# Router-weight transpose packed into one matmul, and the output transpose and residual add moved one expert step later in the MoE phase

A Trainium2 kernel in raw Bass, reviewed for correctness before it was run.

## The reference

~~~python
import numpy as np
import jax
import jax.numpy as jnp
def _softmax(x, axis=-1):
    return jax.nn.softmax(x, axis=axis)
def _gelu(x):
    return jax.nn.gelu(x, approximate=True)
def _silu(x):
    return jax.nn.silu(x)
def _sigmoid(x):
    return jax.nn.sigmoid(x)
def _layernorm(x, axis=-1, eps=1e-05):
    m = jnp.mean(x, axis=axis, keepdims=True)
    v = jnp.var(x, axis=axis, keepdims=True)
    return (x - m) / jnp.sqrt(v + eps)
def _scatter_add(tgt, idx, src, axis=0):
    return tgt.at[idx].add(src)
def _segment_sum(src, seg, n):
    return jax.ops.segment_sum(src, seg, n)
kernel_name = 'mk_adaln_d1_jaxref_r8_563a82'
def setup_inputs(seed: int=0):
    np.random.seed(seed)
    _w = jnp.asarray
    def _L0_attn_setup():
        import jax, jax.numpy as jnp
        import numpy as np
        D_HEAD = 64
        MASK_FILL = -1000000.0
        key = jax.random.key(seed)
        ks = jax.random.split(key, 5)
        batch, seq, d_model, n_heads, d_head = (4, 256, 128, 16, D_HEAD)
        bound_qkv = float(np.sqrt(6.0 / (d_model + n_heads * d_head)))
        bound_out = float(np.sqrt(6.0 / (d_head + n_heads * d_model)))
        return {'resid': jax.random.normal(ks[0], (batch, seq, d_model), dtype=jnp.float32), 'W_Q': jax.random.uniform(ks[1], (d_model, n_heads, d_head), jnp.float32, -bound_qkv, bound_qkv), 'W_K': jax.random.uniform(ks[2], (d_model, n_heads, d_head), jnp.float32, -bound_qkv, bound_qkv), 'W_V': jax.random.uniform(ks[3], (d_model, n_heads, d_head), jnp.float32, -bound_qkv, bound_qkv), 'W_out': jax.random.uniform(ks[4], (d_head, n_heads, d_model), jnp.float32, -bound_out, bound_out), 'b_out': jnp.zeros((d_model,), dtype=jnp.float32)}
    _L0_attn_in = _L0_attn_setup()
    def _L0_ffn_setup():
        import jax, jax.numpy as jnp
        import numpy as np
        from jax import lax
        D = 128
        H = 512
        E = 8
        TOPK = 2
        key = jax.random.key(seed)
        ks = jax.random.split(key, 7)
        s = 0.02
        return {'x': jax.random.normal(ks[0], (2, 256, D), dtype=jnp.float32), 'W1': jax.random.normal(ks[1], (E, D, H), dtype=jnp.float32) * s, 'b1': jnp.zeros((E, H), dtype=jnp.float32), 'W2': jax.random.normal(ks[2], (E, H, D), dtype=jnp.float32) * s, 'b2': jnp.zeros((E, D), dtype=jnp.float32), 'Wr': jax.random.normal(ks[3], (D, E), dtype=jnp.float32) * s, 'br': jnp.zeros((E,), dtype=jnp.float32)}
    _L0_ffn_in = _L0_ffn_setup()
    _L0_c = _w((lambda *s: np.random.randn(*s).astype(np.float32) * 0.05)(16, 128))
    _L0_wmod = _w((lambda *s: np.random.randn(*s).astype(np.float32) * 0.05)(128, 6 * 128) * 128 ** (-0.5))
    _d = {'L0_attn_resid': _L0_attn_in['resid'], 'L0_attn_W_Q': _L0_attn_in['W_Q'], 'L0_attn_W_K': _L0_attn_in['W_K'], 'L0_attn_W_V': _L0_attn_in['W_V'], 'L0_attn_W_out': _L0_attn_in['W_out'], 'L0_attn_b_out': _L0_attn_in['b_out'], 'L0_ffn_W1': _L0_ffn_in['W1'], 'L0_ffn_b1': _L0_ffn_in['b1'], 'L0_ffn_W2': _L0_ffn_in['W2'], 'L0_ffn_b2': _L0_ffn_in['b2'], 'L0_ffn_Wr': _L0_ffn_in['Wr'], 'L0_ffn_br': _L0_ffn_in['br'], 'L0_c': _L0_c, 'L0_wmod': _L0_wmod}
    _x0 = _d['L0_attn_resid']
    _d['L0_attn_resid'] = jax.random.normal(jax.random.fold_in(jax.random.key(seed), 1), (16, 512, 128), dtype=_x0.dtype)
    del _x0
    return _d
def reference(L0_attn_resid, L0_attn_W_Q, L0_attn_W_K, L0_attn_W_V, L0_attn_W_out, L0_attn_b_out, L0_ffn_W1, L0_ffn_b1, L0_ffn_W2, L0_ffn_b2, L0_ffn_Wr, L0_ffn_br, L0_c, L0_wmod):
    def _L0_attn_ref(resid, W_Q, W_K, W_V, W_out, b_out):
        import jax, jax.numpy as jnp
        import numpy as np
        D_HEAD = 64
        MASK_FILL = -1000000.0
        seq = resid.shape[1]
        d_head = W_Q.shape[-1]
        q = jnp.einsum('bsd,dhk->bshk', resid, W_Q)
        k = jnp.einsum('bsd,dhk->bshk', resid, W_K)
        v = jnp.einsum('bsd,dhk->bshk', resid, W_V)
        scores = jnp.einsum('bqhk,bkhd->bhqd', q, k.astype(q.dtype)) if False else jnp.einsum('bqhc,bshc->bhqs', q, k)
        scores = scores / jnp.sqrt(jnp.asarray(d_head, dtype=scores.dtype))
        causal_mask = jnp.triu(jnp.ones((seq, seq), dtype=bool), k=1)
        scores = jnp.where(causal_mask, MASK_FILL, scores)
        probs = jax.nn.softmax(scores, axis=-1)
        z = jnp.einsum('bhqs,bshc->bqhc', probs, v)
        out = jnp.einsum('bqhc,chd->bqd', z, W_out) + b_out
        return out
    def _L0_ffn_ref(x, W1, b1, W2, b2, Wr, br):
        import jax, jax.numpy as jnp
        import numpy as np
        from jax import lax
        D = 128
        H = 512
        E = 8
        TOPK = 2
        B, S, _ = x.shape
        xf = x.reshape(-1, D)
        logits = xf @ Wr + br
        topv, _ = lax.top_k(logits, TOPK)
        thresh = topv[:, TOPK - 1:TOPK]
        masked = jnp.where(logits >= thresh, logits, -jnp.inf)
        weights = jax.nn.softmax(masked, axis=-1)
        h = jax.nn.gelu(jnp.einsum('td,edh->eth', xf, W1) + b1[:, None, :], approximate=False)
        expert_out = jnp.einsum('eth,ehd->etd', h, W2) + b2[:, None, :]
        out = jnp.einsum('etd,te->td', expert_out, weights)
        return out.reshape(B, S, D)
    x = L0_attn_resid
    mod = (_silu(L0_c) @ L0_wmod).reshape(L0_c.shape[0], 6, 1, -1)
    sa, ca, ga, sb, cb, gb = (mod[:, 0], mod[:, 1], mod[:, 2], mod[:, 3], mod[:, 4], mod[:, 5])
    ga = (2 * (ga >= 0) - 1) * jnp.maximum(jnp.abs(ga), 0.25)
    gb = (2 * (gb >= 0) - 1) * jnp.maximum(jnp.abs(gb), 0.25)
    h = _layernorm(x, axis=-1) * (1 + ca) + sa
    x = x + ga * _L0_attn_ref(h, L0_attn_W_Q, L0_attn_W_K, L0_attn_W_V, L0_attn_W_out, L0_attn_b_out)
    h = _layernorm(x, axis=-1) * (1 + cb) + sb
    x = x + gb * _L0_ffn_ref(h, L0_ffn_W1, L0_ffn_b1, L0_ffn_W2, L0_ffn_b2, L0_ffn_Wr, L0_ffn_br)
    return x
_drawn_inputs = setup_inputs
def setup_inputs(seed=0):
    import zlib
    import numpy as np
    out = dict(_drawn_inputs(seed))
    spreads = {'L0_attn_b_out': (0.0, 0.338),
     'L0_ffn_b1': (0.0, 0.8),
     'L0_ffn_b2': (0.0, 0.487),
     'L0_ffn_br': (0.0, 0.46)}
    factors = {'L0_attn_W_Q': 8.0,
     'L0_attn_W_K': 8.0,
     'L0_attn_W_V': 4.134,
     'L0_attn_W_out': 4.081,
     'L0_ffn_W1': 5.97,
     'L0_ffn_W2': 5.39,
     'L0_ffn_Wr': 3.655}
    for name, (base, spread) in spreads.items():
        noise = np.random.default_rng([zlib.crc32(name.encode()), seed]).standard_normal(out[name].shape)
        drawn = base * np.exp(spread * noise) if base else spread * noise
        out[name] = jnp.asarray(drawn.astype(out[name].dtype))
    for name, factor in factors.items():
        out[name] = (out[name] * factor).astype(out[name].dtype)
    return out
~~~

## The kernel before

This version passed the check below.

Parts that the change does not touch are left out, as marked.

~~~python
from contextlib import ExitStack
import concourse.bass as bass
from concourse import mybir
F32 = mybir.dt.float32
F32R = mybir.dt.float32r
ALU = mybir.AluOpType
ACT = mybir.ActivationFunctionType
AX = mybir.AxisListType
ds = bass.ds
P = 128
EPS = 1e-5
NEG = -1e30
BIG = 3e38
GATE_MIN = 0.25
ROW_ORDER = [3, 2, 0, 1]
UNITS = [[3], [2, 0], [1]]
ROW_AT = {3: 0, 2: 512, 0: 896, 1: 1024}
ROW_IN_BANK = {3: 0, 2: 0, 0: 384, 1: 0}
HEAD_COLS = 1280
V_CHUNKS = [[1, 2], [3], [], [4, 5], [6], [7], [], [8]]
V_CHUNKS_FIRST = [[0, 1], [2, 3], [], [4, 5], [6], [7], [], [8]]
def chunks(p, first, last):
    now = (V_CHUNKS_FIRST if first else V_CHUNKS)[p]
    return [] if last and p == 7 else now
KEY_AT = {0: 0, 1: 512, 3: 896, 2: 1024}
def masked_at(h, u):
    return (3 * h, 4 + 2 * h, 1 + h)[u]
def adaln_moe_kernel(nc, resid, W_Q, W_K, W_V, W_out, b_out, W1, b1, W2, b2, Wr, br, c_in, wmod, out):
    B, S, D = resid.shape
    NH, DH = W_Q.shape[1], W_Q.shape[2]
    E, _, H = W1.shape
    NT = S // P
    NP = NH // 2
    HC = H // P
    QK = NH * DH
    SCALE = float(DH) ** -0.5
    assert D == P and S == 512 and DH == 64 and NP == 8 and E == 8 and HC == 4 and B >= 3
    with ExitStack() as ctx:
        def sb(name, shape, dt=F32, at=ctx):
            return at.enter_context(nc.sbuf_tensor(name, shape, dt))
        def sem(name):
            return ctx.enter_context(nc.semaphore(name))
        banks = ctx.enter_context(nc.psum_tensor("banks", [P, 8, 512], F32))
# ... lines 44 to 46 left out
        T_BANK = [g_bank, s_banks[0], s_banks[1], z_bank, g_bank]
        S_BANK = [s_banks[0:2], s_banks[2:4], [z_bank, g_bank]]
# ... lines 49 to 83 left out
        with ExitStack() as pa:
# ... lines 85 to 108 left out
            with ExitStack() as ps:
# ... lines 110 to 139 left out
                with nc.Block() as block:
# ... lines 141 to 150 left out
                    def _(pool):
# ... lines 152 to 160 left out
                        pool.dma_start(bo_col[:, :], b_out.rearrange("(d o) -> d o", o=1)).then_inc(load_kept, 16)
                        pool.dma_start(br_b[:, :], br.partition_broadcast(P)).then_inc(load_kept, 16)
                        pool.dma_start(wr_sb[:, :], Wr).then_inc(load_kept, 16)
                        wo_v = W_out.rearrange("c (n two) d -> two c n d", two=2)
                        for half in range(2):
                            pool.dma_start(raw_wo[half * DH:(half + 1) * DH, :].rearrange("p (n d) -> p n d", n=NP),
                                           wo_v[half]).then_inc(load_w[3], 16)
                        pool.wait_ge(load_kept, 48)
                    @block.tensor
                    def _(pe):
# ... lines 171 to 173 left out
                        pe.transpose(g_bank[:, B:B + E * HC], b1_rows, ident[0:E * HC, 0:E * HC])
                        pe.transpose(g_bank[:, 64:64 + E], b2_rows, ident[0:E, 0:E]).then_inc(cols_ps, 1)
                        pe.wait_ge(silu_ok, 1)
                        pe.wait_ge(load_mod, 16)
                        for j in range(6):
                            mm = pe.matmul(s_banks[0][:, j * B:(j + 1) * B], wmod_sb[:, j * D:(j + 1) * D], silu_c,
                                           start=True, stop=True)
                        mm.then_inc(mod_ps, 1)
                    @block.scalar
                    def _(act):
                        act.wait_ge(cols_ok, 3)
                        act.activation(e_c, c_cols, ACT.Exp, scale=-1.0).then_inc(exp_c, 1)
                        for (hi, lo), raw, load, n in zip(flat_w, raw_w + [raw_wo], load_w, (1, 1, 1, 2)):
                            act.wait_ge(load, 16 * n)
                            act.activation(hi, raw, ACT.Copy).then_inc(w_rounded, 1)
                    @block.vector
                    def _(dve):
# ... lines 191 to 201 left out
                        link(dve.reciprocal(sig_c, e1_c))
                        dve.tensor_tensor(silu_c, c_cols, sig_c, ALU.mult).then_inc(silu_ok, 1)
                        dve.wait_ge(mod_ps, 1)
                        link(dve.tensor_copy(mod_cols[:, :, :].rearrange("p j b -> p (j b)"), s_banks[0][:, 0:6 * B]))
                        for j in (1, 4):
                            link(dve.tensor_scalar(mod_cols[:, j, :], mod_cols[:, j, :], 1.0, None, ALU.add))
                        for g, j in enumerate((2, 5)):
# ... lines 209 to 212 left out
                            dve.scalar_tensor_tensor(out=gate_cols[:, g, :], in0=mag, scalar=GATE_MIN, in1=sign,
                                                     op0=ALU.max, op1=ALU.mult).then_inc(gates_ok, 1)
                        dve.wait_ge(gates_ok, 1)
                        dve.wait_ge(load_kept, 48)
# ... lines 217 to 252 left out
            with nc.Block() as block:
                @block.sync
                def _(sp):
                    def body(b, first, last):
                        if not last:
                            sp.wait_ge(x_in, 16 * b + 16)
                            sp.dma_start(x_all[:, ds((b + 1) * NT, NT), :],
                                         resid[ds(b + 1, 1)].rearrange("b (t p) d -> p (b t) d", p=P))\
                                .then_inc(x_in, 16)
                    batches(sp, body)
                @block.gpsimd
                def _(pool):
                    def inv_std(b):
                        wait_alone(pool, ln_mv, NT * b + NT)
                        pool.tensor_scalar(var_eps[:, :], meanvar[:, :, 1], EPS, 1.0, ALU.add, ALU.mult)\
                            .then_inc(ln_eps, 1)
                        pool.wait_ge(ln_eps, b + 1)
                        pool.tensor_tensor(rstd[:, :], var_eps[:, :], neg_half[:, :], ALU.pow).then_inc(ln_rstd, 1)
                    inv_std(0)
                    def body(b, first, last):
                        for p in range(NP):
                            if p == 2 and not last:
                                inv_std(b + 1)
                            wait_alone(pool, rden, pair(1, b, p) + 1)
                            for h in range(2):
                                for r in ROW_ORDER:
# ... lines 279 to 285 left out
                def _(pe):
# ... lines 287 to 302 left out
                    def h_transposes(b):
                        pe.wait_ge(ln_xn, NT * b + NT)
                        for t in range(NT):
                            mm = pe.transpose(s_banks[3][:, t * P:(t + 1) * P], xn[:, t, :], ident[:, :])
                        mm.then_inc(lnT_ps, 1)
                    def scores(b, p, u, begin, young):
                        if u == 0:
# ... lines 310 to 319 left out
                        for r in UNITS[u]:
# ... lines 321 to 323 left out
                            for q, k, start, stop in ((q_hi2, k_hi2, True, False), (q_lo2, k_hi2, False, False),
                                                      (q_hi2, k_lo2, False, True)):
                                for h in range(2):
                                    own = slice(h * DH, (h + 1) * DH)
                                    mm = pe.matmul(S_BANK[u][h][:, at:at + n], q[own, p % 2, rows],
                                                   k[own, p % 2, 0:n], start=start, stop=stop)
                        mm.then_inc(s_ps, 1)
                    T_UNITS = [[(0, 0, r, r * P) for r in range(4)],
                               [(0, 1, r, (r - 1) * P) for r in range(1, 4)] + [(0, 3, 3, 384)],
# ... lines 333 to 335 left out
                    def transposes(b, p, u, begin, step=None):
# ... lines 337 to 346 left out
                        for h, c, r, at in T_UNITS[u]:
                            src = ROW_AT[r] + c * P
                            mm = pe.transpose(T_BANK[u][:, at:at + P], probs[:, p % 2, h, src:src + P], ident[:, :])
                        mm.then_inc(t_ps, 1)
                    def weigh_values(b, p, step=None):
                        if step is not None:
# ... lines 353 to 356 left out
                        for c in range(NT):
                            for h in range(2):
                                n = S - c * P
                                hc = (2 * p + h) * DH
                                mm = pe.matmul(z_bank[h * DH:(h + 1) * DH, c * P:S], v_sb[:, c, hc:hc + DH],
                                               probs_T[:, h, KEY_AT[c]:KEY_AT[c] + n], start=(c == 0), stop=(c == NT - 1))
                        mm.then_inc(z_ps, 1)
                    def values(b, p, n, i):
                        t, half = i % 4, (i // 4) % 2
# ... lines 366 to 371 left out
                    def project_out(b, half, masked):
                        pe.wait_ge(z_done, pair(1, b, 4 * half + 4))
                        pe.wait_ge(s_masked, masked)
                        for p in range(4 * half, 4 * half + 4):
# ... lines 376 to 378 left out
                            mm = pe.matmul(s_banks[3], wo[0][:, p, :], z_lo[:, p, :], start=False, stop=end)
                        mm.then_inc(o_ps, 1)
                    def attention_T(b, masked):
                        pe.wait_ge(o_gated, b + 1)
                        if masked is not None:
                            pe.wait_ge(s_masked, masked)
                        for t in range(NT):
                            mm = pe.transpose(s_banks[3][:, t * P:(t + 1) * P], attn_T[:, t * P:(t + 1) * P], ident[:, :])
                        mm.then_inc(oT_ps, 1)
                    def body(b, first, last):
                        if first:
# ... lines 390 to 448 left out
                def _(act):
                    def h_evac(b):
# ... lines 451 to 453 left out
                        act.activation(hf[:, :], s_banks[3], ACT.Identity, bias=mod_cols[:, 0, ds(b, 1)],
                                       scale=mod_cols[:, 1, ds(b, 1)]).then_inc(h_full, 1)
                    def round_q(b, p, reused):
                        act.wait_ge(qk_ps, pair(2, b, p) + 1)
                        if reused:
                            act.wait_ge(s_ps, pair(3, b, p) - 3)
                        act.activation(q_hi2[:, p % 2, :], q_bank, ACT.Copy).then_inc(q_hi, 1)
                    def round_k(b, p):
                        act.wait_ge(qk_ps, pair(2, b, p) + 2)
                        act.activation(k_hi2[:, p % 2, :], k_bank, ACT.Copy).then_inc(k_hi, 1)
                    def evac_T(b, p, u, begin):
                        act.wait_ge(t_ps, pair(5, b, p) + u + 1)
                        if not begin:
                            act.wait_ge(z_ps, pair(1, b, p))
                        act.activation(probs_T[:, u // 2, 512:1024], T_BANK[u], ACT.Copy).then_inc(t_act, 1)
                    def exponentials(b, p, h, u, rows=None):
                        for i, r in enumerate(UNITS[u]):
# ... lines 471 to 477 left out
                    def round_h(b):
                        act.wait_ge(h_full, b + 1)
                        if not isinstance(b, int) or b > 0:
                            act.wait_ge(qk_ps, pair(2, b, 0))
                        act.activation(h_hi[:, :], hf[:, :], ACT.Copy).then_inc(h_rounded, 1)
                    def round_z(b, p):
                        act.wait_ge(z_ps, pair(1, b, p) + 1)
                        act.activation(z_hi[:, p, :], z_bank, ACT.Copy).then_inc(z_rounded, 1)
                    def half_out(b):
                        act.wait_ge(o_ps, 2 * b + 1)
                        if not isinstance(b, int) or b > 0:
                            act.wait_ge(o_gated, b)
                        act.activation(o_part[:, :], s_banks[3], ACT.Identity, bias=bo_gated[:, ds(b, 1)],
                                       scale=gate_cols[:, 0, ds(b, 1)]).then_inc(o_half, 1)
                    def values_out(b, n, i):
                        cols = slice((i // 4) % 2 * 512, (i // 4) % 2 * 512 + 512)
                        act.wait_ge(v_ps, 8 * b + i + 1)
                        act.activation(v_sb[:, i % 4, cols], s_banks[2 + n], ACT.Copy).then_inc(v_done, 1)
                    h_evac(0)
                    round_h(0)
# ... lines 498 to 538 left out
                def _(dve):
# ... lines 540 to 593 left out
                    def gate_attention(b):
# ... lines 595 to 598 left out
                        dve.scalar_tensor_tensor(out=attn_T[:, :], in0=s_banks[3], scalar=gate_cols[:, 0, ds(b, 1)],
                                                 in1=o_part[:, :], op0=ALU.mult, op1=ALU.add).then_inc(o_gated, 1)
                    def add_attention(b):
                        dve.wait_ge(oT_ps, b + 1)
# ... lines 603 to 657 left out
        with ExitStack() as pb:
            def sbb(name, shape, dt=F32):
                return sb(name, shape, dt, pb)
            h2_hi = sbb("h2_hi", [P, S], F32R)
            h2_lo = sbb("h2_lo", [P, S], F32R)
            w1_hi = sbb("w1_hi", [P, E, H], F32R)
            w1_lo = sbb("w1_lo", [P, E, H], F32R)
            w2_hi = sbb("w2_hi", [P, E, HC, D], F32R)
            w2_lo = sbb("w2_lo", [P, E, HC, D], F32R)
            hidden = sbb("hidden", [P, 2, HC, S])
            hid_hi = sbb("hid_hi", [P, 2, HC, S], F32R)
            hid_lo = sbb("hid_lo", [P, 2, HC, S], F32R)
            w_raw = sbb("w_raw", [P, E, H])
            assert H == S and E == 2 * HC and HC * D == H
            logits = sbb("logits", [P, NT, E])
            top = sbb("top", [P, NT, E])
            chosen = sbb("chosen", [P, NT, E])
            shifted = sbb("shifted", [P, NT, E])
            expd = sbb("expd", [P, NT, E])
            kept = sbb("kept", [P, NT, E])
            w_now = sbb("w_now", [P, NT, P])
            w_sum = sbb("w_sum", [P, NT])
            w_rsum = sbb("w_rsum", [P, NT])
            w_T = sbb("w_T", [E, S])
            w_rows = sbb("w_rows", [P, E, S])
            w_kept = nc.dram_tensor("w_kept", [B, E, S], F32)
            y_w = sbb("y_w", [P, S])
            acc = sbb("acc", [P, S])
            acc_gated = sbb("acc_gated", [P, S])
            y_result = sbb("y_result", [P, NT, D])
            y_banks = [banks[:, 4, :], banks[:, 5, :]]
            hT_bank, wT_bank, out_bank = banks[:, 6, :], banks[:, 6, :], banks[:, 6, :]
            logit_bank = banks[:, 7, 0:NT * E]
            def tile_of(x, b, t):
                return x[:, ds(b * NT + t, 1), :].rearrange("p a d -> p (a d)")
            def w_parts(layer, e):
                if layer == 1:
                    return w1_hi[:, e, :], w1_lo[:, e, :]
                return tuple(w[:, e, :, :].rearrange("p c d -> p (c d)") for w in (w2_hi, w2_lo))
            def raw_of(layer, e):
                return hidden[:, 1, e, :] if layer == 2 and e < HC else w_raw[:, e, :]
            def expert(b, e):
                return E * b + e
            load_w = [[sem(f"load_w{layer}_{e}") for e in range(E)] for layer in (1, 2)]
            w_hi_ok, w_split_ok, w_now_clear = sem("w_hi_ok"), sem("w_split_ok"), sem("w_now_clear")
            r_stat, r_mv, r_eps, r_rstd, r_xn = (sem(f"r_{n}") for n in ("stat", "mv", "eps", "rstd", "xn"))
            r_T_ps, r_full, r_hi, r_lo = (sem(f"r_{n}") for n in ("T_ps", "full", "hi", "lo"))
            r_logit_ps, r_shift, r_exp, r_w, r_wT_ps, r_wT = (
                sem(f"r_{n}") for n in ("logit_ps", "shift", "exp", "w", "wT_ps", "wT"))
            w_written = sem("w_written")
            w_laid = [sem(f"w_laid_{e}") for e in range(E)]
            r_chain = sem("r_chain")
            hid_ps, hid, hid_hi_act, hid_hi_dve, hid_lo_ok = (
                sem(n) for n in ("hid_ps", "hid", "hid_hi_act", "hid_hi_dve", "hid_lo_ok"))
            y_ps, y_weighted, y_summed, y_gated, out_ps = (
                sem(n) for n in ("y_ps", "y_weighted", "y_summed", "y_gated", "out_ps"))
            y_out, stored = sem("y_out"), sem("stored")
            with nc.Block() as block:
                @block.tensor
                def _(pe):
                    def norm_T(b):
                        pe.wait_ge(r_xn, NT * b + NT)
                        for t in range(NT):
                            mm = pe.transpose(hT_bank[:, t * P:(t + 1) * P], xn[:, t, :], ident[:, :])
                        mm.then_inc(r_T_ps, 1)
                    def router_logits(b):
                        pe.wait_ge(r_full, b + 1)
                        for t in range(NT):
                            mm = pe.matmul(logit_bank[:, t * E:(t + 1) * E], hf[:, t * P:(t + 1) * P],
                                           wr_sb[:, :], start=True, stop=True)
                        mm.then_inc(r_logit_ps, 1)
                    def weights_T(b):
                        pe.wait_ge(r_w, b + 1)
                        for t in range(NT):
                            mm = pe.transpose(wT_bank[:, t * P:(t + 1) * P], w_now[:, t, :], ident[:, :])
                        mm.then_inc(r_wT_ps, 1)
                    def first_layer(b, e, begin):
                        if e == 0:
                            pe.wait_ge(r_lo, b + 1)
                        for c in range(HC):
                            if not begin:
                                pe.wait_ge(hid, HC * expert(b, e - 1) + c + 1)
                            cols = slice(c * P, (c + 1) * P)
                            pe.matmul(banks[:, c, :], w1_hi[:, e, cols], h2_hi[:, :], start=True, stop=False)
                            pe.matmul(banks[:, c, :], w1_lo[:, e, cols], h2_hi[:, :], start=False, stop=False)
                            pe.matmul(banks[:, c, :], w1_hi[:, e, cols], h2_lo[:, :], start=False, stop=True)\
                                .then_inc(hid_ps, 1)
                    def second_layer(b, e, young):
                        y_bank = y_banks[e % 2]
                        if not young:
                            pe.wait_ge(y_weighted, expert(b, e) - 1)
                        for c in range(HC):
# ... lines 750 to 753 left out
                            mm = pe.matmul(y_bank, w2_hi[:, e, c, :], lo, start=False, stop=(c == HC - 1))
                        mm.then_inc(y_ps, 1)
                    def sum_T(b):
                        pe.wait_ge(y_gated, b + 1)
                        for t in range(NT):
                            mm = pe.transpose(out_bank[:, t * P:(t + 1) * P], acc_gated[:, t * P:(t + 1) * P],
                                              ident[:, :])
                        mm.then_inc(out_ps, 1)
                    def body(b, first, last):
                        for e in range(E):
                            if first:
                                pe.wait_ge(w_split_ok, e + 1)
                            first_layer(b, e, first and e == 0)
                            if e == 0 and first:
                                weights_T(0)
                            if first and e > 0:
                                pe.wait_ge(w_split_ok, E + e)
                            if e > 0:
                                second_layer(b, e - 1, first and e < 3)
                            elif not first:
                                second_layer(b - 1, E - 1, False)
                            if e == 1 and not first:
                                sum_T(b - 1)
                            if not last and e == 3:
                                norm_T(b + 1)
                            if not last and e == 4:
                                router_logits(b + 1)
                            if not last and e == 6:
                                weights_T(b + 1)
                            if first and e == E - 1:
                                pe.wait_ge(w_split_ok, 2 * E)
                    norm_T(0)
                    router_logits(0)
                    batches(pe, body)
                    second_layer(B - 1, E - 1, False)
                    sum_T(B - 1)
                @block.gpsimd
                def _(pool):
                    def inv_std(b):
                        wait_alone(pool, r_mv, NT * b + NT)
                        pool.tensor_scalar(var_eps[:, :], meanvar[:, :, 1], EPS, 1.0, ALU.add, ALU.mult).then_inc(r_eps, 1)
                        pool.wait_ge(r_eps, b + 1)
                        pool.tensor_tensor(rstd[:, :], var_eps[:, :], neg_half[:, :], ALU.pow).then_inc(r_rstd, 1)
                    def summed(b, e):
                        return (E - 1) * b + e
                    def add_expert(b, e):
                        wait_alone(pool, y_weighted, expert(b, e) + 1)
                        if e > 1:
                            wait_alone(pool, y_summed, summed(b, e - 1))
                        pool.tensor_tensor(acc[:, :], acc[:, :], y_w[:, :], ALU.add).then_inc(y_summed, 1)
                    def body(b, first, last):
                        if not first:
                            add_expert(b - 1, E - 1)
                        if not last:
                            inv_std(b + 1)
                        for e in range(1, E - 1):
                            add_expert(b, e)
                    inv_std(0)
                    pool.memset(w_now[:, :, :], 0.0).then_inc(w_now_clear, 1)
                    batches(pool, body)
                    add_expert(B - 1, E - 1)
                @block.scalar
                def _(act):
                    def h_evac(b):
                        act.wait_ge(r_T_ps, b + 1)
                        if not isinstance(b, int) or b > 0:
                            act.wait_ge(r_lo, b)
                        act.activation(hf[:, :], hT_bank, ACT.Identity, bias=mod_cols[:, 3, ds(b, 1)],
                                       scale=mod_cols[:, 4, ds(b, 1)]).then_inc(r_full, 1)
                    def logit_exp(b):
                        act.wait_ge(r_shift, b + 1)
                        act.activation(expd[:, :, :], shifted[:, :, :], ACT.Exp).then_inc(r_exp, 1)
                    def round_h(b):
                        act.wait_ge(r_full, b + 1)
                        if not isinstance(b, int) or b > 0:
                            act.wait_ge(hid_ps, HC * expert(b, 0))
                        act.activation(h2_hi[:, :], hf[:, :], ACT.Copy).then_inc(r_hi, 1)
                    def weights_out(b):
                        act.wait_ge(r_wT_ps, b + 1)
                        if not isinstance(b, int) or b > 0:
                            act.wait_ge(w_written, 16 * b)
                        act.activation(w_T[:, :], wT_bank[0:E, :], ACT.Copy).then_inc(r_wT, 1)
                    def gate_sum(b):
                        act.wait_ge(y_summed, (E - 1) * (b + 1))
                        if not isinstance(b, int) or b > 0:
                            act.wait_ge(out_ps, b)
                        act.activation(acc_gated[:, :], acc[:, :], ACT.Identity,
                                       scale=gate_cols[:, 1, ds(b, 1)]).then_inc(y_gated, 1)
                    def round_w(layer, e):
                        act.wait_ge(load_w[layer - 1][e], 16)
                        act.activation(w_parts(layer, e)[0], raw_of(layer, e), ACT.Copy).then_inc(w_hi_ok, 1)
                    def hidden_chunk(b, e, c, young):
                        act.wait_ge(hid_ps, HC * expert(b, e) + c + 1)
                        if not young:
                            act.wait_ge(hid_lo_ok, HC * expert(b, e - 2) + c + 1)
                        act.activation(hidden[:, e % 2, c, :], banks[:, c, :], ACT.Gelu,
                                       bias=b1_cols[:, e * HC + c:e * HC + c + 1]).then_inc(hid, 1)
                    def round_chunk(b, e, c, young):
                        act.wait_ge(hid, HC * expert(b, e) + c + 1)
                        if not young:
                            act.wait_ge(y_ps, expert(b, e - 1))
                        act.activation(hid_hi[:, e % 2, c, :], hidden[:, e % 2, c, :], ACT.Copy).then_inc(hid_hi_act, 1)
                    def body(b, first, last):
                        for e in range(E):
                            young = first and e < 2
                            if first and e == 1:
                                for other in range(HC):
                                    round_w(2, other)
                                act.wait_ge(w_split_ok, E + HC)
                            if first and HC <= e + 2 < E:
                                round_w(2, e + 2)
# ... lines 865 to 890 left out
                def _(dve):
                    CHAIN = 5 + NT
# ... lines 893 to 904 left out
                    def norm_rows(b):
                        dve.wait_ge(r_rstd, b + 1)
                        for t in range(NT):
                            dve.tensor_scalar(xn[:, t, :], tile_of(x_all, b, t), meanvar[:, t, 0:1], rstd[:, t:t + 1],
                                              ALU.subtract, ALU.mult).then_inc(r_xn, 1)
                    def rest_h(b):
                        dve.wait_ge(r_hi, b + 1)
# ... lines 912 to 914 left out
                        dve.wait_ge(r_logit_ps, b + 1)
                        link(b, dve.tensor_tensor(logits[:, :, :], logit_bank.rearrange("p (t e) -> p t e", t=NT),
                                                  br_b[:, :].unsqueeze(1).broadcast_to([P, NT, E]), ALU.add))
                        for t in range(NT):
                            link(b, dve.max(out=top[:, t, :], in_=logits[:, t, :]))
                        dve.tensor_tensor(shifted[:, :, :], logits[:, :, :],
                                          top[:, :, 0:1].broadcast_to([P, NT, E]), ALU.subtract).then_inc(r_shift, 1)
                        link(b, dve.tensor_tensor(chosen[:, :, :], logits[:, :, :],
                                                  top[:, :, 1:2].broadcast_to([P, NT, E]), ALU.is_ge))
                    def weights(b):
                        dve.wait_ge(r_exp, b + 1)
                        link(b, dve.tensor_tensor(kept[:, :, :], expd[:, :, :], chosen[:, :, :], ALU.mult))
                        link(b, dve.tensor_reduce(w_sum[:, :], kept[:, :, :], AX.X, ALU.add))
                        link(b, dve.reciprocal(w_rsum[:, :], w_sum[:, :]))
                        rsum = w_rsum[:, :].unsqueeze(2).broadcast_to([P, NT, E])
                        if isinstance(b, int) and b == 0:
                            dve.wait_ge(w_now_clear, 1)
                        dve.tensor_tensor(w_now[:, :, 0:E], kept[:, :, :], rsum, ALU.mult).then_inc(r_w, 1)
                        assert links[0] == CHAIN
                    def split_w(i, layer, e):
                        hi, lo = w_parts(layer, e)
                        dve.wait_ge(w_hi_ok, i + 1)
                        dve.tensor_tensor(lo, raw_of(layer, e), hi.bitcast(F32), ALU.subtract).then_inc(w_split_ok, 1)
                    def rest_chunk(b, e, c, young):
                        hi, full = hid_hi[:, e % 2, c, :], hidden[:, e % 2, c, :]
                        if c < 2:
                            dve.wait_ge(hid_hi_act, 2 * expert(b, e) + c + 1)
                        else:
                            dve.wait_ge(hid, HC * expert(b, e) + c + 1)
                            if not young:
                                dve.wait_ge(y_ps, expert(b, e - 1))
                            dve.tensor_copy(hi, full).then_inc(hid_hi_dve, 1)
                            dve.wait_ge(hid_hi_dve, 2 * expert(b, e) + c - 1)
                        dve.tensor_tensor(hid_lo[:, e % 2, c, :], full, hi.bitcast(F32), ALU.subtract)\
                            .then_inc(hid_lo_ok, 1)
                    def weigh_expert(b, e, begin):
# ... lines 951 to 956 left out
                        dve.scalar_tensor_tensor(out=acc[:, :] if e == 0 else y_w[:, :], in0=y_banks[e % 2],
                                                 scalar=b2_cols[:, e:e + 1], in1=w_rows[:, e, :],
                                                 op0=ALU.add, op1=ALU.mult).then_inc(y_weighted, 1)
                    def finish(b, begin):
                        dve.wait_ge(out_ps, b + 1)
                        if not begin:
                            dve.wait_ge(stored, 16 * b)
                        dve.tensor_tensor(y_result[:, :, :], out_bank.rearrange("p (t d) -> p t d", t=NT),
                                          x_all[:, ds(b * NT, NT), :], ALU.add).then_inc(y_out, 1)
                    def body(b, first, last):
                        for e in range(E):
                            young = first and e < 2
                            if first:
                                for other in (range(HC) if e == 1 else (e + 2,) if HC <= e + 2 < E else ()):
                                    split_w(E + other, 2, other)
                            for c in range(HC):
                                if e == 7 and c == 1 and not last:
                                    rest_h(b + 1)
                                rest_chunk(b, e, c, young)
                            if e > 0:
                                weigh_expert(b, e - 1, first and e == 1)
                            elif not first:
                                weigh_expert(b - 1, E - 1, False)
                            if not last and e == 1:
                                norm_stats(b + 1)
                            if e == 1 and not first:
                                finish(b - 1, isinstance(b, int) and b == 1)
                            if not last and e == 2:
                                norm_rows(b + 1)
                            if not last and e == 4:
                                choose(b + 1)
                            if not last and e == 5:
                                weights(b + 1)
                    norm_stats(0)
                    norm_rows(0)
                    rest_h(0)
                    choose(0)
                    for e in range(E):
                        split_w(e, 1, e)
                    weights(0)
                    batches(dve, body)
                    weigh_expert(B - 1, E - 1, False)
                    finish(B - 1, False)
                @block.sync
                def _(sp):
                    for e in range(E):
                        sp.dma_start(raw_of(1, e), W1[e]).then_inc(load_w[0][e], 16)
                    for e in range(E):
                        if e >= HC:
                            sp.wait_ge(w_split_ok, e + 1)
                        sp.dma_start(raw_of(2, e).rearrange("p (c d) -> p c d", c=HC),
                                     W2[e].rearrange("(c p) d -> p c d", p=P)).then_inc(load_w[1][e], 16)
                    def lay_weights(b, first):
                        sp.wait_ge(r_wT, b + 1)
                        sp.dma_start(w_kept[ds(b, 1)].rearrange("b e s -> e (b s)"), w_T[:, :]).then_inc(w_written, 16)
                        sp.wait_ge(w_written, 16 * (b + 1))
                        for e in range(E):
                            if not first:
                                sp.wait_ge(y_weighted, expert(b - 1, e) + 1)
                            sp.dma_start(w_rows[:, e, :], w_kept[ds(b, 1), e, :].rearrange("b s -> (b s)").partition_broadcast(P))\
                                .then_inc(w_laid[e], 16)
                    def store(b):
                        sp.wait_ge(y_out, b + 1)
                        sp.dma_start(out[ds(b, 1)].rearrange("b (t p) d -> p (b t) d", p=P), y_result[:, :, :])\
                            .then_inc(stored, 16)
                    def body(b, first, last):
                        if first:
                            lay_weights(0, True)
                        else:
                            store(b - 1)
# ... lines 1027 to 1029 left out
                    store(B - 1)
                    sp.wait_ge(stored, 16 * B)
_INS = ["L0_attn_resid", "L0_attn_W_Q", "L0_attn_W_K", "L0_attn_W_V", "L0_attn_W_out", "L0_attn_b_out",
        "L0_ffn_W1", "L0_ffn_b1", "L0_ffn_W2", "L0_ffn_b2", "L0_ffn_Wr", "L0_ffn_br", "L0_c", "L0_wmod"]
def kernel(**inputs):
# ... lines 1035 to 1040 left out
    for name in _INS:
        a = _np.ascontiguousarray(inputs[name])
        arrays[f"in_{name}_dram"] = a
        args.append(nc.dram_tensor(f"in_{name}_dram", a.shape, _mybir.dt.from_np(a.dtype), kind="ExternalInput").ap())
    shape = inputs["L0_attn_resid"].shape
    args.append(nc.dram_tensor("out_0_dram", shape, _mybir.dt.from_np(_np.dtype("float32")), kind="ExternalOutput").ap())
# ... lines 1047 to 1050 left out
~~~

## The change

The router weights of a batch are now stored densely as `[P, NT, E]`, so a single TensorE transpose yields a `[NT * E, P]` block in place of four transposes of zero-padded tiles. This removes the Pool memset and its semaphore, and the store DMA rearranges the block into `w_kept`. The previous batch's `sum_T` and `finish` also move from expert step 1 to step 2. That gives the gated sum longer to arrive before TensorE waits for it, and the next batch's normalisation goes ahead of the residual add on VectorE.

~~~diff
--- before.py
+++ after.py
@@ -674,12 +674,12 @@
             chosen = sbb("chosen", [P, NT, E])
             shifted = sbb("shifted", [P, NT, E])
             expd = sbb("expd", [P, NT, E])
             kept = sbb("kept", [P, NT, E])
-            w_now = sbb("w_now", [P, NT, P])
+            w_now = sbb("w_now", [P, NT, E])
             w_sum = sbb("w_sum", [P, NT])
             w_rsum = sbb("w_rsum", [P, NT])
-            w_T = sbb("w_T", [E, S])
+            w_T = sbb("w_T", [NT * E, P])
             w_rows = sbb("w_rows", [P, E, S])
             w_kept = nc.dram_tensor("w_kept", [B, E, S], F32)
             y_w = sbb("y_w", [P, S])
             acc = sbb("acc", [P, S])
@@ -698,9 +698,9 @@
                 return hidden[:, 1, e, :] if layer == 2 and e < HC else w_raw[:, e, :]
             def expert(b, e):
                 return E * b + e
             load_w = [[sem(f"load_w{layer}_{e}") for e in range(E)] for layer in (1, 2)]
-            w_hi_ok, w_split_ok, w_now_clear = sem("w_hi_ok"), sem("w_split_ok"), sem("w_now_clear")
+            w_hi_ok, w_split_ok = sem("w_hi_ok"), sem("w_split_ok")
             r_stat, r_mv, r_eps, r_rstd, r_xn = (sem(f"r_{n}") for n in ("stat", "mv", "eps", "rstd", "xn"))
             r_T_ps, r_full, r_hi, r_lo = (sem(f"r_{n}") for n in ("T_ps", "full", "hi", "lo"))
             r_logit_ps, r_shift, r_exp, r_w, r_wT_ps, r_wT = (
                 sem(f"r_{n}") for n in ("logit_ps", "shift", "exp", "w", "wT_ps", "wT"))
@@ -727,11 +727,10 @@
                                            wr_sb[:, :], start=True, stop=True)
                         mm.then_inc(r_logit_ps, 1)
                     def weights_T(b):
                         pe.wait_ge(r_w, b + 1)
-                        for t in range(NT):
-                            mm = pe.transpose(wT_bank[:, t * P:(t + 1) * P], w_now[:, t, :], ident[:, :])
-                        mm.then_inc(r_wT_ps, 1)
+                        pe.transpose(wT_bank[0:NT * E, 0:P], w_now[:, :, :].rearrange("p t e -> p (t e)"), ident[:, :])\
+                            .then_inc(r_wT_ps, 1)
                     def first_layer(b, e, begin):
                         if e == 0:
                             pe.wait_ge(r_lo, b + 1)
                         for c in range(HC):
@@ -771,9 +770,9 @@
                             if e > 0:
                                 second_layer(b, e - 1, first and e < 3)
                             elif not first:
                                 second_layer(b - 1, E - 1, False)
-                            if e == 1 and not first:
+                            if e == 2 and not first:
                                 sum_T(b - 1)
                             if not last and e == 3:
                                 norm_T(b + 1)
                             if not last and e == 4:
@@ -808,9 +807,8 @@
                             inv_std(b + 1)
                         for e in range(1, E - 1):
                             add_expert(b, e)
                     inv_std(0)
-                    pool.memset(w_now[:, :, :], 0.0).then_inc(w_now_clear, 1)
                     batches(pool, body)
                     add_expert(B - 1, E - 1)
                 @block.scalar
                 def _(act):
@@ -831,9 +829,9 @@
                     def weights_out(b):
                         act.wait_ge(r_wT_ps, b + 1)
                         if not isinstance(b, int) or b > 0:
                             act.wait_ge(w_written, 16 * b)
-                        act.activation(w_T[:, :], wT_bank[0:E, :], ACT.Copy).then_inc(r_wT, 1)
+                        act.activation(w_T[:, :], wT_bank[0:NT * E, 0:P], ACT.Copy).then_inc(r_wT, 1)
                     def gate_sum(b):
                         act.wait_ge(y_summed, (E - 1) * (b + 1))
                         if not isinstance(b, int) or b > 0:
                             act.wait_ge(out_ps, b)
@@ -926,11 +924,9 @@
                         link(b, dve.tensor_tensor(kept[:, :, :], expd[:, :, :], chosen[:, :, :], ALU.mult))
                         link(b, dve.tensor_reduce(w_sum[:, :], kept[:, :, :], AX.X, ALU.add))
                         link(b, dve.reciprocal(w_rsum[:, :], w_sum[:, :]))
                         rsum = w_rsum[:, :].unsqueeze(2).broadcast_to([P, NT, E])
-                        if isinstance(b, int) and b == 0:
-                            dve.wait_ge(w_now_clear, 1)
-                        dve.tensor_tensor(w_now[:, :, 0:E], kept[:, :, :], rsum, ALU.mult).then_inc(r_w, 1)
+                        dve.tensor_tensor(w_now[:, :, :], kept[:, :, :], rsum, ALU.mult).then_inc(r_w, 1)
                         assert links[0] == CHAIN
                     def split_w(i, layer, e):
                         hi, lo = w_parts(layer, e)
                         dve.wait_ge(w_hi_ok, i + 1)
@@ -978,12 +974,12 @@
                             elif not first:
                                 weigh_expert(b - 1, E - 1, False)
                             if not last and e == 1:
                                 norm_stats(b + 1)
-                            if e == 1 and not first:
-                                finish(b - 1, isinstance(b, int) and b == 1)
                             if not last and e == 2:
                                 norm_rows(b + 1)
+                            if e == 2 and not first:
+                                finish(b - 1, isinstance(b, int) and b == 1)
                             if not last and e == 4:
                                 choose(b + 1)
                             if not last and e == 5:
                                 weights(b + 1)
@@ -1007,9 +1003,10 @@
                         sp.dma_start(raw_of(2, e).rearrange("p (c d) -> p c d", c=HC),
                                      W2[e].rearrange("(c p) d -> p c d", p=P)).then_inc(load_w[1][e], 16)
                     def lay_weights(b, first):
                         sp.wait_ge(r_wT, b + 1)
-                        sp.dma_start(w_kept[ds(b, 1)].rearrange("b e s -> e (b s)"), w_T[:, :]).then_inc(w_written, 16)
+                        sp.dma_start(w_kept[ds(b, 1)].rearrange("b e (t p) -> t e (b p)", p=P), w_T[:, :])\
+                            .then_inc(w_written, 16)
                         sp.wait_ge(w_written, 16 * (b + 1))
                         for e in range(E):
                             if not first:
                                 sp.wait_ge(y_weighted, expert(b - 1, e) + 1)
~~~

## The check

The check is the build for the chip, then a run in the instruction-level simulator with its race detector on. The run must end, and the outputs must be finite and agree with the reference within bounds. The ways it can end:

A. it passes
B. a data race: two accesses to the same memory (SBUF, PSUM or DRAM) that nothing orders, a PSUM bank conflict among them
C. a semaphore race: a wait that different increments can meet, or an increment or clear that is not ordered with a wait and can change what the wait sees
D. deadlock or hang: instructions wait on each other for ever, whether the build finds the cycle, the simulator stops, or the run times out
E. NaN or inf turns up in an output or on the way
F. wrong values: finite, but they differ from the reference by more than the check allows
G. a read of memory that was never written or still holds another tile's data, or an access out of bounds
H. the build refuses the kernel: no space, an operand or instruction that the hardware rules do not allow, or a check of the builder such as low-precision accumulation
I. the chip stops the program with an error

## The review, before the run

**Bank 6 (highest risk).** `hT_bank`, `wT_bank` and `out_bank` are all `banks[:, 6, :]`. Per middle batch b, TensorE writes the bank three times: `sum_T(b-1)` now at e==2, `norm_T(b+1)` at e==3, `weights_T(b+1)` at e==6. Each result must be read before the next write.

*`finish(b-1)` against `norm_T(b+1)`.* `finish` on VectorE reads all 512 columns on 128 partitions. `norm_T` overwrites the same bytes, and its only wait is `pe.wait_ge(r_xn, NT * b + NT)`.

Before the change, VectorE ran `finish(b-1)` at e==1 and `norm_rows(b+1)` at e==2. The last `r_xn` increment therefore also showed that the read was over. Now `norm_rows(b+1)` comes first and `finish(b-1)` follows it.

Take b=1. `norm_rows(2)` brings `r_xn` to 12, and only then does VectorE start `finish(0)`. `norm_T(2)` waits for exactly 12.

Other possible edges from VectorE to TensorE before `norm_T(b+1)`:
- `second_layer(b, 2)` waits `y_weighted >= expert(b, 2) - 1 = 8b+1`. That is `weigh_expert(b, 0)`, in VectorE's e==1 step, before `finish`.
- Its operands `hid_lo` and, for c >= 2, `hid_hi` of expert (b,2) come from `rest_chunk(b, 2, c)`, at the start of VectorE's e==2 step, also before `finish` (for c < 2 ScalarE's `round_chunk` makes `hid_hi`, and `rest_chunk` waits for it). Its chunk waits are in elided lines, but this data needs nothing later.
- `first_layer(b, 3)` waits on `hid` of expert (b,2). Those ScalarE instructions depend on `hid_lo_ok` of expert (b,0).
- `y_out`, the increment of `finish`, is waited on only by SP's `store`. SP gives nothing to TensorE before this point.

No chain closes it. The timing is tight too: after `rest_chunk(b, 2, 3)` TensorE has only the tail of `second_layer(b, 2)` left and then parks on `r_xn`. The increment that releases it is also where VectorE goes on to `finish`. By the Trainium skill's VectorE page, an fp32 `tensor_tensor` of 512 elements takes about 690 ns, a wide window. The PSUM page treats a TensorE write and a VectorE read of one bank and quadrant as a collision.

The pair exists for b = 1 to B-2, because `finish` needs `not first` and `norm_T` needs `not last`.

**Other uses of bank 6, safe.** `weights_T(b+1)` waits `r_w`, which follows `r_exp`, the logits and `r_full`, so `h_evac` has read the bank. `sum_T` waits `y_gated`. ScalarE's order and the weighting chain through `w_laid` put `weights_out` before that.

**Packed transpose, safe.** The input is `[128, 32]`, the identity `[128, 128]`, the output `[32, 128]`. Row t*8+e holds expert e of tile t. ScalarE reads exactly `wT_bank[0:NT * E, 0:P]`, so no unwritten PSUM is read.

**`w_now`, safe.** Every column is now written by the final multiply, so the memset and `w_now_clear` are not needed. No other waiter on that semaphore is visible. The removed wait was not a `link`, so `CHAIN` still holds.

**Store layout.** `"b e (t p) -> t e (b p)"` gives element (t, e, p) the offset e*512 + t*128 + p. That is source order for partition t*8+e, and the broadcast read of `w_kept[b, e, :]` still gets token order. The source is `[32, 128]` and the destination `[4, 8, 128]`: equal counts, unequal ranks. A strict shape check in the builder would refuse it. The SBUF side keeps its partitions in dim 0, so addressing is sound.

**Counts, safe.** `r_wT_ps` still rises by one per batch, `w_written` by 16, `out_ps`, `y_out` and `stored` as before. `w_T` reuse still waits `w_written >= 16 * b`.

**Deadlock, none found.** `finish(b-1)` waits `out_ps >= b` from `sum_T(b-1)` at TensorE's e==2 step. That needs nothing VectorE does after `finish`. Tail calls after the loop are unchanged.

**Numerics.** The arithmetic is the same.

Least trusted place: the order of `norm_rows(b + 1)` and `finish(b - 1, ...)` in VectorE's e==2 step.

Chances: A 5%, B 80%, C 1%, D 2%, E 1%, F 3%, G 1%, H 6%, I 1%.

Forecast: B

## The result

The version failed with a data race.

~~~text
PsumBankConflict: PSUM bank conflict (core 0): PE WRITE(banks) and the earlier DVE READ(banks) both use PSUM bank 6, partitions 0-31, and nothing orders them: the earlier instruction is DVE instruction #3359 and engine PE is only synchronized with DVE instructions through #3358. Two engines may not access one 2048-byte PSUM bank within the same 32-partition quadrant at the same time, reads included and whether or not their bytes overlap (here partitions 0-127 on DVE and 0-127 on PE): the bank is one single-ported RAM per partition and the hardware does not arbitrate. On trn2 the NEFF runs to completion and NRT reports TRAINIUM_NC_ERROR_TYPE_PSUM_COLLISION (NRT_EXEC_COMPLETED_WITH_ERR, code 1004), a colliding read can return corrupted data and a colliding Activation or DVE write is mostly dropped; measured for every pairing of a PE write, an Activation read or write and a DVE read or write in one block, clean across quadrants and across banks. Order the two with a semaphore wait, or put them on different banks. (neuron-cc's scheduler fences such pairs, in a pass concourse does not run; Tile serializes the accesses to each PSUM bank.)
Prior Instruction I-7403 : DVE TensorTensor out=[dt.float32@y_result_set:[[512, 128], [1, 512]]] in=[dt.float32@banks_set+3072:[[4096, 128], [1, 512]], dt.float32@x_all_set:R[DVE_tmp_7410][[8192, 128], [1, 512]]] op=AluOpType.add  update:S[y_out]++1
Current Instruction I-5641 :  PE Matmult wait:S[r_xn]>=R[PE_tmp_5638] out=[dt.float32@banks_set+3072:[[4096, 128], [1, 128]]] in=[dt.float32@ident_set:[[128, 128], [1, 128]], dt.float32@xn_set:[[512, 128], [1, 128]]] start_tensor_calc=True stop_tensor_calc=True is_transpose=True tile_size=(128, 128) tile_position=(0, 0) 
~~~

## The repair

A later version passed the same check. Against the failing version:

~~~diff
--- before.py
+++ after.py
@@ -768,18 +768,20 @@
                             if first and e > 0:
                                 pe.wait_ge(w_split_ok, E + e)
                             if e > 0:
                                 second_layer(b, e - 1, first and e < 3)
                             elif not first:
                                 second_layer(b - 1, E - 1, False)
                             if e == 2 and not first:
                                 sum_T(b - 1)
                             if not last and e == 3:
+                                if not first:
+                                    pe.wait_ge(y_out, b)
                                 norm_T(b + 1)
                             if not last and e == 4:
                                 router_logits(b + 1)
                             if not last and e == 6:
                                 weights_T(b + 1)
                             if first and e == E - 1:
                                 pe.wait_ge(w_split_ok, 2 * E)
                     norm_T(0)
                     router_logits(0)
~~~

## Why

**The fault.** `out_bank` and `hT_bank` are two names for `banks[:, 6, :]`. `finish(b - 1)` reads all of that bank on VectorE, and `norm_T(b + 1)` on TensorE writes all of it. Nothing orders the write after the read.

`norm_T` has one wait of its own: `pe.wait_ge(r_xn, NT * b + NT)`. In the version before, that wait also covered the read, though no line said so. VectorE ran `finish(b-1)` at `e == 1` and `norm_rows(b+1)` at `e == 2`. The last `r_xn` increment came from an instruction later than the residual add on the same engine, so seeing it proved the add was over.

The change moves `finish` to `e == 2` and places it below `norm_rows(b + 1)`. The events in a middle trip are now these (steps 1 and 2 may come in either order, and nothing orders steps 3 and 4):

1. TensorE runs `sum_T(b-1)` at `e == 2` and fills bank 6.
2. VectorE runs the four `tensor_scalar` instructions of `norm_rows(b+1)`. The fourth brings `r_xn` to `NT * (b + 1) + NT`; with b = 1 that is 12.
3. VectorE starts the `tensor_tensor` of `finish(b-1)`, which reads bank 6.
4. TensorE reaches `e == 3`, passes its wait on that same `r_xn` value, and transposes into bank 6.

**The message.** The earlier instruction is the add with `update:S[y_out]++1`, reading `banks_set+3072` (6 × 512). The later one is a transpose of `xn_set` with `wait:S[r_xn]` to the same address. TensorE is "only synchronized with DVE instructions through #3358", while the add is #3359. That one-instruction gap fits an `r_xn` increment from the last compute instruction before the add, as the code order gives.

**Nothing else ordered the two.** `second_layer(b, 2)` waits for `y_weighted` of 8b + 1, which `weigh_expert(b, 0)` gives in VectorE's `e == 1` step. The operands that VectorE makes for that layer come from `rest_chunk(b, 2, c)`, also ahead of `finish`. In the lines shown, only SP's `store` waited on `y_out`.

**The repair.** `pe.wait_ge(y_out, b)` before `norm_T(b + 1)` removes the fault. `finish` raises `y_out` once per batch, so `finish(b-1)` is the b-th increment and a value of b means that its read has completed. `if not first` only skips trip 0, which has no earlier `finish`. This is a real ordering on the completed read, so it cures the fault and does not merely quiet the detector.

The wait closes no cycle. `finish(b-1)` waits for `out_ps` from `sum_T(b-1)`, which TensorE issues at `e == 2`, before the new wait. The repaired version passed.

**What had no part in it.** The repair keeps the packed transpose, the dense `w_now`, the removed memset, the new `w_T` shape and the store rearrangement, and it passes. It also keeps `sum_T` and `finish` at `e == 2`. The later step is therefore not wrong in itself; the edge was lost by running `norm_rows` ahead of `finish` without a wait to replace it. Putting `finish` back above `norm_rows` within `e == 2` should restore the old implied edge; not run.

**Not settled.** The wait in the message is held in a register, and the message does not itself name the trip in which the detector stopped. No wrong output value was shown.

## On a chip

Yes, it can do harm on a chip. The Trainium skill's PSUM page reports that a TensorE write overlapping a VectorE read in one bank and quadrant raises `PSUM_COLLISION` (status 1004) and that the colliding read mostly returns wrong data; from the code alone, the transposes could also overwrite columns that the residual add has not yet read. How often the two would overlap on a chip was not run.

## The review in hindsight

The forecast was right, and so was the cause. The deciding step was to list the three names of bank 6 and ask, for each write, which semaphore shows that the previous read has ended. That led to "The last `r_xn` increment therefore also showed that the read was over", an edge that held only through VectorE's program order and that the swap removed. The review then tested the other possible edges (`y_weighted`, the `hid_hi` and `hid_lo` operands, `hid`, `y_out`) before concluding that none closed it. The tool's #3358 and #3359 match its account.

Its doubt about the store DMA, "equal counts, unequal ranks", proved unfounded: the build accepted the transfer, and the repaired version passes with it unchanged.

## What to carry to other kernels

When an instruction is moved later on an in-order engine, list the semaphores that the instructions it moved past increment. A wait on one of them may have been standing in for "the moved instruction has finished too", and that meaning is lost without any change to the wait. Where several names alias one PSUM bank, find for each write the wait that proves the last read of the bank is over, and prefer a semaphore that the reader itself increments, as `y_out` does in the repair.
